# A change to a kernel

A Trainium2 kernel in Tile for eight cores. Each change is traced through the code before it is run; then its result is given, and at the end why.

## The inputs

From the reference program:

~~~python
kernel_name = 'mk_seq_postln_d1_jaxref_r4_c9b5e2'
~~~

The reference program's inputs, by name, type and shape, before any split over the cores:

~~~text
L0_attn_x: bfloat16 [8, 2048, 256]
L0_attn_Wq: bfloat16 [256, 256]
L0_attn_bq: bfloat16 [256]
L0_attn_Wk: bfloat16 [256, 256]
L0_attn_bk: bfloat16 [256]
L0_attn_Wv: bfloat16 [256, 256]
L0_attn_bv: bfloat16 [256]
L0_attn_Wo: bfloat16 [256, 256]
L0_attn_bo: bfloat16 [256]
L0_attn_rw: bfloat16 [16, 16, 64]
L0_ffn_Wg: bfloat16 [256, 1024]
L0_ffn_bg: bfloat16 [1024]
L0_ffn_Wu: bfloat16 [256, 1024]
L0_ffn_bu: bfloat16 [1024]
L0_ffn_Wd: bfloat16 [1024, 256]
L0_ffn_bd: bfloat16 [256]
L0_ffn_Wq: bfloat16 [256, 512]
L0_ffn_keys: bfloat16 [4, 64, 2, 64]
L0_ffn_down_embed: bfloat16 [1024, 256]
L0_ffn_up_embed: bfloat16 [1024, 256]
~~~

## The kernel

This version passes the check below.

~~~python
import concourse.bass as bass
import concourse.tile as tile
from concourse import mybir
from concourse.masks import make_identity
F32 = mybir.dt.float32
BF16 = mybir.dt.bfloat16
I32 = mybir.dt.int32
ALU = mybir.AluOpType
ACTF = mybir.ActivationFunctionType
AX = mybir.AxisListType
def input_shard_spec():
    return {"L0_attn_x": (("core_a", "core_b", "hbm"), None, None)}
def kernel(tc: tile.TileContext, ins: dict, outs: list) -> None:
    nc = tc.nc
    out = outs[0][:]
    x_in = ins["L0_attn_x"][:]
    A = lambda n: ins["L0_attn_" + n][:]
    Fi = lambda n: ins["L0_ffn_" + n][:]
    V, S, P, T = nc.vector, nc.scalar, nc.gpsimd, nc.tensor
    EPS = 1e-6
    LNEPS = 1e-5
    from contextlib import ExitStack
    with ExitStack() as st:
        pool = lambda name, bufs: st.enter_context(tc.sbuf_pool(name=name, bufs=bufs))
        psum = lambda name, bufs: st.enter_context(tc.psum_pool(name=name, bufs=bufs))
        cp = pool("const", 1)
        p2 = pool("p2", 2)
        pa_st = ExitStack()
        pa = pa_st.enter_context(tc.sbuf_pool(name="pa", bufs=1))
        pa3 = pa_st.enter_context(tc.sbuf_pool(name="pa3", bufs=3))
        ps_mm = psum("ps_mm", 4)
        ps_sm = psum("ps_sm", 2)
        ps_g = psum("ps_g", 2)
        MM = lambda: ps_mm.tile([128, 512], F32, name="mm", tag="mm")
        x_sb = pa.tile([128, 16, 256], BF16, name="x_sb")
        xv = x_in[0].rearrange("(p t) d -> p t d", t=16)
        wk = cp.tile([128, 2, 256], BF16, name="wk")
        wv = cp.tile([128, 2, 256], BF16, name="wv")
        wq = cp.tile([128, 2, 256], BF16, name="wq")
        wo = cp.tile([128, 2, 256], BF16, name="wo")
        rwl = pa.tile([128, 2, 64], BF16, name="rwl")
        brow = cp.tile([128, 2, 256], BF16, name="brow")
        bcol_in = pa.tile([32, 128], BF16, name="bcol_in")
        wg = cp.tile([128, 2, 1024], BF16, name="wg")
        wu = cp.tile([128, 2, 1024], BF16, name="wu")
        de = pa.tile([128, 8, 256], BF16, name="de")
        ue = cp.tile([128, 8, 256], BF16, name="ue")
        wd = cp.tile([128, 8, 256], BF16, name="wd")
        wfq = pa.tile([128, 2, 4, 2, 64], BF16, name="wfq")
        keys = pa.tile([128, 2, 128], BF16, name="keys")
        ident = cp.tile([128, 128], BF16, name="ident")
        make_identity(nc, ident[:])
        bvb = pa.tile([128, 256], BF16, name="bvb")
        V.memset(brow[:], 0.0)
        w2 = lambda a: a.rearrange("(c p) e -> p c e", p=128)
        vec = lambda a: a.rearrange("(c p) -> c p", p=128)
        ld = nc.sync.dma_start
        ld2 = nc.scalar.dma_start
        ld(out=x_sb[:, 0:4, :], in_=xv[:, 0:4, :])
        ld2(out=wk[:], in_=w2(A("Wk")))
        ld(out=bcol_in[18:20, :], in_=vec(A("bk")))
        ld2(out=bcol_in[16:18, :], in_=vec(A("bq")))
        ld(out=x_sb[:, 4:8, :], in_=xv[:, 4:8, :])
        ld2(out=rwl[:], in_=A("rw").rearrange("(c h) e f -> (h e) c f", c=2))
        ld(out=wv[:], in_=w2(A("Wv")))
        ld2(out=bcol_in[0:8, :], in_=vec(Fi("bg")))
        ld2(out=bcol_in[8:16, :], in_=vec(Fi("bu")))
        ld(out=x_sb[:, 8:12, :], in_=xv[:, 8:12, :])
        ld(out=wq[:], in_=w2(A("Wq")))
        ld(out=x_sb[:, 12:16, :], in_=xv[:, 12:16, :])
        ld(out=bvb[:], in_=A("bv").partition_broadcast(128))
        ld(out=wo[:], in_=w2(A("Wo")))
        ld(out=brow[0:1, 0, :], in_=A("bo").unsqueeze(0))
        ld(out=brow[0:1, 1, :], in_=Fi("bd").unsqueeze(0))
        ld(out=keys[:], in_=w2(Fi("keys").rearrange("h k p n -> (h k) (p n)")))
        for dc in range(2):
            src = Fi("Wq")[dc * 128:(dc + 1) * 128, :].rearrange("d (p h n) -> d p h n", p=2, h=4)
            for pp in range(2):
                ld(out=wfq[:, dc, :, pp, :], in_=src[:, pp])
        ld(out=de[:], in_=w2(Fi("down_embed")))
        ld(out=wg[:], in_=w2(Fi("Wg")))
        ld(out=wu[:], in_=w2(Fi("Wu")))
        ld(out=wd[:], in_=w2(Fi("Wd")))
        ld(out=ue[:], in_=w2(Fi("up_embed")))
        hm_i = cp.tile([128, 8], I32, name="hm_i")
        P.iota(hm_i[:], [[-16, 8]], base=0, channel_multiplier=1)
        hm1 = cp.tile([128, 8], BF16, name="hm1")
        hm = cp.tile([128, 8], BF16, name="hm")
        V.tensor_scalar(out=hm1[:], in0=hm_i[:], scalar1=0.0, scalar2=None, op0=ALU.is_ge)
        V.scalar_tensor_tensor(out=hm[:], in0=hm_i[:], scalar=15.0, in1=hm1[:], op0=ALU.is_le, op1=ALU.mult)
        rwb = cp.tile([128, 2, 8, 64], BF16, name="rwb")
        for c in range(2):
            V.tensor_tensor(out=rwb[:, c], in0=rwl[:, c].unsqueeze(1).to_broadcast([128, 8, 64]),
                            in1=hm[:].unsqueeze(2).to_broadcast([128, 8, 64]), op=ALU.mult)
        rwf = rwb[:].rearrange("p c h f -> p c (h f)")
        ones0 = cp.tile([128, 128], BF16, name="ones0")
        P.memset(ones0[:], 0.0)
        P.memset(ones0[0:1, :], 1.0)
        epsc = cp.tile([128, 128], BF16, name="epsc")
        P.memset(epsc[:], EPS)
        kvm = cp.tile([128, 8, 34], BF16, name="kvm")
        P.memset(kvm[:], 0.0)
        P.memset(kvm[0:64, :, 0:16], 1.0)
        P.memset(kvm[0:64, :, 32:33], 1.0)
        P.memset(kvm[64:128, :, 16:32], 1.0)
        P.memset(kvm[64:128, :, 33:34], 1.0)
        kio = cp.tile([128, 512], I32, name="kio")
        P.iota(kio[:], [[0, 8], [1, 64]], base=0, channel_multiplier=0)
        iotaJ = cp.tile([128, 128, 2], BF16, name="iotaJ")
        P.iota(iotaJ[:], [[1, 128], [0, 2]], base=0, channel_multiplier=0, allow_small_or_imprecise_dtypes=True)
        iota8 = cp.tile([128, 8, 32], BF16, name="iota8")
        P.iota(iota8[:], [[1, 8], [0, 32]], base=0, channel_multiplier=0, allow_small_or_imprecise_dtypes=True)
        tokm = cp.tile([128, 4, 32], BF16, name="tokm")
        P.memset(tokm[:], 0.0)
        for q in range(4):
            P.memset(tokm[32 * q:32 * q + 32, q, :], 1.0)
        mhalf = cp.tile([128, 4], F32, name="mhalf")
        P.memset(mhalf[:], -0.5)
        bct = ps_sm.tile([128, 32], BF16, name="bct", tag="sm")
        T.transpose(bct[:, 0:20], bcol_in[0:20, :], ident[0:20, 0:20])
        bcol = cp.tile([128, 20], F32, name="bcol")
        V.tensor_copy(out=bcol[:], in_=bct[:, 0:20])
        BG = lambda c: bcol[:, c:c + 1]
        BU = lambda c: bcol[:, 8 + c:9 + c]
        BQ = lambda m: bcol[:, 16 + m:17 + m]
        BK = lambda m: bcol[:, 18 + m:19 + m]
        onec = cp.tile([128, 1], BF16, name="onec")
        P.memset(onec[:], 1.0)
        xT = cp.tile([128, 2, 2048], BF16, name="xT")
        vext = pa.tile([128, 16, 8, 34], BF16, name="vext")
        P.memset(vext[:, :, :, 32:34], 1.0)
        kv = ps_g.tile([128, 8, 34], F32, name="kv", tag="g")
        xs = ps_g.tile([128, 2], F32, name="xs", tag="g")
        def make_q(b):
            bs = slice(b * 512, b * 512 + 512)
            qT = p2.tile([128, 2, 512], BF16, name="qT")
            for m in range(2):
                pp = MM()
                for dc in range(2):
                    T.matmul(pp[:], wq[:, dc, m * 128:m * 128 + 128], xT[:, dc, bs], start=dc == 0, stop=dc == 1)
                S.activation(out=qT[:, m, :], in_=pp[:], func=ACTF.Identity, bias=BQ(m), scale=1.0)
            qp = p2.tile([128, 8, 512], BF16, name="qp")
            for m in range(2):
                pps = [MM() for _ in range(4)]
                for r in range(4):
                    rs_ = slice(32 * r, 32 * r + 32)
                    T.matmul(pps[r][:], rwf[rs_, m, r * 128:r * 128 + 128], qT[rs_, m, :], start=True, stop=True)
                for r in range(4):
                    S.activation(out=qp[:, m * 4 + r, :], in_=pps[r][:], func=ACTF.Relu)
            return qp
        for b in range(4):
            bs = slice(b * 512, b * 512 + 512)
            tp = ps_sm.tile([128, 2, 512], BF16, name="tp", tag="sm")
            for t in range(4):
                for dc in range(2):
                    T.transpose(tp[:, dc, t * 128:t * 128 + 128], x_sb[:, 4 * b + t, dc * 128:dc * 128 + 128], ident[:])
            V.tensor_copy(out=xT[:, :, bs], in_=tp[:])
            kT = pa3.tile([128, 2, 512], BF16, name="kT")
            for m in range(2):
                kp_ = MM()
                for dc in range(2):
                    T.matmul(kp_[:], wk[:, dc, m * 128:m * 128 + 128], xT[:, dc, bs], start=dc == 0, stop=dc == 1)
                S.activation(out=kT[:, m, :], in_=kp_[:], func=ACTF.Identity, bias=BK(m), scale=1.0)
            for t2 in range(2):
                vp = MM()
                for u in range(2):
                    tt = 4 * b + 2 * t2 + u
                    for dc in range(2):
                        T.matmul(vp[:, u * 256:u * 256 + 256], xT[:, dc, tt * 128:tt * 128 + 128], wv[:, dc, :],
                                 start=dc == 0, stop=dc == 1)
                tt0 = 4 * b + 2 * t2
                S.activation(out=vext[:, tt0:tt0 + 2, :, 0:32].rearrange("p t a b -> p (t a) b"),
                             in_=vp[:].rearrange("p (a b) -> p a b", b=32), func=ACTF.Copy)
                kpt = pa3.tile([128, 2, 2, 4, 128], BF16, name="kpt")
                pps = [MM() for _ in range(4)]
                for u in range(2):
                    for m in range(2):
                        for r in range(4):
                            rs_ = slice(32 * r, 32 * r + 32)
                            c0 = (u * 2 + m) * 128
                            t0 = (2 * t2 + u) * 128
                            T.matmul(pps[r][:, c0:c0 + 128], kT[rs_, m, t0:t0 + 128],
                                     rwf[rs_, m, r * 128:r * 128 + 128], start=True, stop=True)
                for r in range(4):
                    o = kpt[:, :, :, r, :].rearrange("p u m f -> p (u m) f")
                    i = pps[r][:].rearrange("p (a f) -> p a f", f=128)
                    if r < 2:
                        V.tensor_scalar(out=o, in0=i, scalar1=0.0, scalar2=None, op0=ALU.max)
                    else:
                        S.activation(out=o, in_=i, func=ACTF.Relu)
                for u in range(2):
                    tt = tt0 + u
                    for pr in range(8):
                        T.matmul(kv[:, pr, :], kpt[:, u, pr // 4, pr % 4, :], vext[:, tt, pr, :],
                                 start=(tt == 0 and pr == 0), stop=False, skip_group_check=True)
                    for dc in range(2):
                        T.matmul(xs[:, dc:dc + 1], x_sb[:, tt, dc * 128:dc * 128 + 128], onec[:],
                                 start=(tt == 0 and dc == 0), stop=(tt == 15), skip_group_check=True)
        qp0 = make_q(0)
        xse = pa.tile([128, 2, 128], BF16, name="xse")
        V.tensor_scalar(out=xse[:], in0=xs[:].unsqueeze(2).to_broadcast([128, 2, 128]), scalar1=EPS, scalar2=None, op0=ALU.mult)
        for dc in range(2):
            T.matmul(kv[:, :, 0:32], xse[:, dc, :], wv[:, dc, :], start=False, stop=dc == 1, skip_group_check=True)
        ksm = pa.tile([128, 8], F32, name="ksm")
        V.tensor_scalar(out=ksm[:], in0=kv[:, :, 32], scalar1=EPS * 2048, scalar2=None, op0=ALU.add)
        t1 = pa.tile([128, 8, 32], F32, name="t1")
        V.tensor_tensor(out=t1[:], in0=bvb[:].rearrange("p (a b) -> p a b", b=32),
                        in1=ksm[:].unsqueeze(2).to_broadcast([128, 8, 32]), op=ALU.mult)
        kvf = pa.tile([128, 8, 34], F32, name="kvf")
        V.tensor_tensor(out=kvf[:, :, 0:32], in0=kv[:, :, 0:32], in1=t1[:], op=ALU.add)
        V.tensor_copy(out=kvf[:, :, 32:34], in_=ksm[:].unsqueeze(2).to_broadcast([128, 8, 2]))
        kvb = cp.tile([128, 8, 34], BF16, name="kvb")
        V.tensor_tensor(out=kvb[:], in0=kvf[:], in1=kvm[:], op=ALU.mult)
        deT = cp.tile([128, 2, 1024], BF16, name="deT")
        for dc in range(2):
            tp = ps_sm.tile([128, 8, 128], BF16, name="tp2", tag="sm")
            for c in range(8):
                T.transpose(tp[:, c, :], de[:, c, dc * 128:dc * 128 + 128], ident[:])
            V.tensor_copy(out=deT[:, dc, :], in_=tp[:].rearrange("p a b -> p (a b)"))
        keyT = cp.tile([128, 2, 128], BF16, name="keyT")
        tp = ps_sm.tile([128, 2, 128], BF16, name="tp3", tag="sm")
        for c in range(2):
            T.transpose(tp[:, c, :], keys[:, c, :], ident[:])
        V.tensor_copy(out=keyT[:], in_=tp[:])
        wfqT = pa.tile([128, 4, 256], BF16, name="wfqT")
        tp = ps_sm.tile([128, 4, 256], BF16, name="tp4", tag="sm")
        for h in range(4):
            for dc in range(2):
                T.transpose(tp[:, h, dc * 128:dc * 128 + 128], wfq[:, dc, h].rearrange("d p n -> d (p n)"), ident[:])
        V.tensor_copy(out=wfqT[:], in_=tp[:])
        wsim = cp.tile([128, 2, 512], BF16, name="wsim")
        for dc in range(2):
            for pp in range(2):
                wp = MM()
                for h in range(4):
                    T.matmul(wp[:, h * 64:h * 64 + 64], wfqT[pp * 64:pp * 64 + 64, h, dc * 128:dc * 128 + 128],
                             keyT[pp * 64:pp * 64 + 64, h // 2, (h % 2) * 64:(h % 2) * 64 + 64], start=True, stop=True)
                S.copy(out=wsim[:, dc, pp * 256:pp * 256 + 256], in_=wp[:, 0:256])
        dp = st.enter_context(tc.tile_pool(name="land", bufs=1, space=bass.MemoryType.DRAM))
        every = [dp.tile([8, 128, 1024], BF16, name="every%d" % b) for b in range(3)]
        lastland = [cp.tile([128, 8, 256], BF16, name="ll%d" % t) for t in range(4)]
        pa_st.close()
        p3 = st.enter_context(tc.sbuf_pool(name="p3", bufs=3, reuse_waits="tile"))
        def ln_tile(yp, dst):
            bst = p3.tile([128, 6], F32, name="bst")
            V.bn_stats(out=bst[:], in_=yp)
            mv = p3.tile([128, 2], F32, name="mv")
            V.bn_aggr(out=mv[:], in_=bst[:])
            sd = p3.tile([128, 1], F32, name="sd")
            V.tensor_scalar(out=sd[:], in0=mv[:, 1:2], scalar1=LNEPS, scalar2=None, op0=ALU.add)
            rs = p3.tile([128, 1], F32, name="rs")
            P.tensor_tensor(out=rs[:], in0=sd[:], in1=mhalf[:, 0:1], op=ALU.pow)
            nm = p3.tile([128, 1], F32, name="nm")
            V.scalar_tensor_tensor(out=nm[:], in0=mv[:, 0:1], scalar=-1.0, in1=rs[:], op0=ALU.mult, op1=ALU.mult)
            S.activation(out=dst, in_=yp, func=ACTF.Identity, scale=rs[:], bias=nm[:])
        def stage1(b, qp):
            ob = p2.tile([128, 4, 256], BF16, name="obf")
            for t in range(4):
                at = ps_sm.tile([128, 8, 34], F32, name="at", tag="sm")
                T.matmul(at[:], epsc[:], kvb[:], start=True, stop=False, skip_group_check=True)
                for pr in range(8):
                    T.matmul(at[:, pr, :], qp[:, pr, t * 128:t * 128 + 128], kvb[:, pr, :], start=False, stop=pr == 7,
                             skip_group_check=True)
                nr = p3.tile([128, 8, 2], F32, name="nr")
                V.tensor_scalar(out=nr[:], in0=at[:, :, 32:34], scalar1=EPS, scalar2=None, op0=ALU.add)
                rn = p3.tile([128, 8, 2], F32, name="rn")
                V.reciprocal(out=rn[:], in_=nr[:])
                V.tensor_tensor(out=ob[:, t, :].rearrange("p (a h d) -> p a h d", a=8, h=2),
                                in0=at[:, :, 0:32].rearrange("p a (h d) -> p a h d", h=2),
                                in1=rn[:].unsqueeze(3).to_broadcast([128, 8, 2, 16]), op=ALU.mult)
            oT = p2.tile([128, 2, 512], BF16, name="oT")
            x1 = p2.tile([128, 4, 256], BF16, name="x1")
            x1T = p2.tile([128, 2, 512], BF16, name="x1T")
            for t in range(4):
                ts = slice(t * 128, t * 128 + 128)
                gs = slice(b * 512 + t * 128, b * 512 + t * 128 + 128)
                tp = ps_sm.tile([128, 2, 128], BF16, name="tpo", tag="sm")
                for dc in range(2):
                    T.transpose(tp[:, dc, :], ob[:, t, dc * 128:dc * 128 + 128], ident[:])
                S.copy(out=oT[:, :, ts], in_=tp[:])
                yp = MM()
                yp = yp[:, 0:256]
                T.matmul(yp, ones0[:], brow[:, 0, :], start=True, stop=False)
                for dc in range(2):
                    T.matmul(yp[:, dc * 128:dc * 128 + 128], xT[:, dc, gs], ident[:], start=False, stop=False)
                for dc in range(2):
                    T.matmul(yp, oT[:, dc, ts], wo[:, dc, :], start=False, stop=dc == 1)
                ln_tile(yp, x1[:, t, :])
                tp = ps_sm.tile([128, 2, 128], BF16, name="tpo", tag="sm")
                for dc in range(2):
                    T.transpose(tp[:, dc, :], x1[:, t, dc * 128:dc * 128 + 128], ident[:])
                S.copy(out=x1T[:, :, ts], in_=tp[:])
            return x1T
        def topk(b, x1T):
            tv = p2.tile([128, 2, 16, 8], F32, name="tv")
            for t in range(4):
                sp = ps_sm.tile([128, 512], F32, name="sim", tag="sm")
                for dc in range(2):
                    T.matmul(sp[:], x1T[:, dc, t * 128:t * 128 + 128], wsim[:, dc, :], start=dc == 0, stop=dc == 1)
                pk = p3.tile([128, 512], I32, name="pk")
                V.scalar_tensor_tensor(out=pk[:], in0=sp[:].bitcast(I32), scalar=-64, in1=kio[:],
                                       op0=ALU.bitwise_and, op1=ALU.bitwise_or)
                pkf = pk[:].bitcast(F32)
                for pp in range(2):
                    for h in range(4):
                        V.max(out=tv[:, pp, t * 4 + h, :], in_=pkf[:, (pp * 4 + h) * 64:(pp * 4 + h) * 64 + 64])
            ti = p2.tile([128, 2, 16, 8], I32, name="ti")
            V.tensor_scalar(out=ti[:], in0=tv[:].bitcast(I32), scalar1=63, scalar2=None, op0=ALU.bitwise_and)
            cv = p2.tile([128, 16, 20], F32, name="cv")
            ci = p2.tile([128, 16, 20], F32, name="ci")
            cj = p2.tile([128, 16, 20], I32, name="cj")
            segs = [(0, 1, 8, 0), (1, 2, 4, 8), (2, 4, 2, 12), (4, 8, 1, 16)]
            for (a0, a1, nb, off) in segs:
                na = a1 - a0
                shp = [128, 16, na, nb]
                o4 = lambda tl: tl[:, :, off:off + na * nb].rearrange("p g (a b) -> p g a b", a=na)
                xa = lambda tl: tl[:, 0, :, a0:a1].unsqueeze(3).to_broadcast(shp)
                yb = lambda tl: tl[:, 1, :, 0:nb].unsqueeze(2).to_broadcast(shp)
                V.tensor_tensor(out=o4(cv), in0=xa(tv), in1=yb(tv), op=ALU.add)
            tx = p2.tile([128, 16, 8], F32, name="tx")
            P.tensor_scalar(out=tx[:], in0=ti[:, 0], scalar1=64.0, scalar2=None, op0=ALU.mult)
            ty = p2.tile([128, 16, 8], F32, name="ty")
            P.tensor_copy(out=ty[:], in_=ti[:, 1])
            for (a0, a1, nb, off) in segs:
                na = a1 - a0
                shp = [128, 16, na, nb]
                P.tensor_tensor(out=ci[:, :, off:off + na * nb].rearrange("p g (a b) -> p g a b", a=na),
                                in0=tx[:, :, a0:a1].unsqueeze(3).to_broadcast(shp),
                                in1=ty[:, :, 0:nb].unsqueeze(2).to_broadcast(shp), op=ALU.add)
            P.tensor_scalar(out=cj[:], in0=ci[:], scalar1=1023.0, scalar2=None, op0=ALU.min)
            cpk = p2.tile([128, 16, 20], I32, name="cpk")
            V.scalar_tensor_tensor(out=cpk[:], in0=cv[:].bitcast(I32), scalar=-1024, in1=cj[:],
                                   op0=ALU.bitwise_and, op1=ALU.bitwise_or)
            sel = p2.tile([128, 16, 8], F32, name="sel")
            for g in range(16):
                V.max(out=sel[:, g, :], in_=cpk[:, g, :].bitcast(F32))
            df = p2.tile([128, 16, 8], F32, name="df")
            V.tensor_tensor(out=df[:], in0=sel[:], in1=sel[:, :, 0:1].to_broadcast([128, 16, 8]), op=ALU.subtract)
            ex = p2.tile([128, 16, 8], F32, name="ex")
            S.activation(out=ex[:], in_=df[:], func=ACTF.Exp)
            sm = p2.tile([128, 16], F32, name="smx")
            V.tensor_reduce(out=sm[:], in_=ex[:], axis=AX.X, op=ALU.add)
            rc = p2.tile([128, 16], F32, name="rc")
            V.reciprocal(out=rc[:], in_=sm[:])
            pb = p2.tile([128, 16, 8], BF16, name="pb")
            V.tensor_tensor(out=pb[:], in0=ex[:], in1=rc[:].unsqueeze(2).to_broadcast([128, 16, 8]), op=ALU.mult)
            li = p2.tile([128, 128], I32, name="li")
            V.tensor_scalar(out=li[:], in0=sel[:].rearrange("p a b -> p (a b)").bitcast(I32), scalar1=127, scalar2=None,
                            op0=ALU.bitwise_and)
            hi = p2.tile([128, 128], I32, name="hi")
            V.tensor_scalar(out=hi[:], in0=sel[:].rearrange("p a b -> p (a b)").bitcast(I32), scalar1=7, scalar2=7,
                            op0=ALU.logical_shift_right, op1=ALU.bitwise_and)
            lb = p2.tile([128, 128], BF16, name="lb")
            V.tensor_copy(out=lb[:], in_=li[:])
            hb = p2.tile([128, 128], BF16, name="hb")
            V.tensor_copy(out=hb[:], in_=hi[:])
            lT = p2.tile([128, 4, 32], BF16, name="lT")
            hT = p2.tile([128, 4, 32], BF16, name="hT")
            pT = p2.tile([128, 4, 32], BF16, name="pT")
            V.transpose(lT[:].rearrange("p a b -> p (a b)"), lb[:])
            V.transpose(hT[:].rearrange("p a b -> p (a b)"), hb[:])
            V.transpose(pT[:].rearrange("p a b -> p (a b)"), pb[:].rearrange("p a b -> p (a b)"))
            return lT, hT, pT
        def onehots(t, lT, hT, pT):
            Y = p3.tile([128, 16, 128, 2], BF16, name="Y")
            V.tensor_tensor(out=Y[:], in0=lT[:, t, :].rearrange("p (a b) -> p a b", b=2).unsqueeze(2).to_broadcast([128, 16, 128, 2]),
                            in1=iotaJ[:].unsqueeze(1).to_broadcast([128, 16, 128, 2]), op=ALU.is_equal)
            X = p3.tile([128, 8, 32], BF16, name="X")
            V.tensor_tensor(out=X[:], in0=hT[:, t, :].unsqueeze(1).to_broadcast([128, 8, 32]), in1=iota8[:], op=ALU.is_equal)
            pm = p3.tile([128, 4, 32], BF16, name="pm")
            P.tensor_tensor(out=pm[:], in0=pT[:, t, :].unsqueeze(1).to_broadcast([128, 4, 32]), in1=tokm[:], op=ALU.mult)
            XP = p3.tile([128, 8, 4, 32], BF16, name="XP")
            P.tensor_tensor(out=XP[:], in0=X[:].unsqueeze(2).to_broadcast([128, 8, 4, 32]),
                            in1=pm[:].unsqueeze(1).to_broadcast([128, 8, 4, 32]), op=ALU.mult)
            return Y, XP
        def stage3(b, x1T, ids):
            hid = p2.tile([128, 8, 512], BF16, name="hid")
            Sz = p2.tile([128, 8, 512], BF16, name="Sz")
            for c in range(8):
                cs_ = slice(c * 128, c * 128 + 128)
                gp = MM()
                for dc in range(2):
                    T.matmul(gp[:], wg[:, dc, cs_], x1T[:, dc, :], start=dc == 0, stop=dc == 1)
                sg = p3.tile([128, 512], BF16, name="sg")
                S.activation(out=sg[:], in_=gp[:], func=ACTF.Silu, bias=BG(c), scale=1.0)
                up = MM()
                for dc in range(2):
                    T.matmul(up[:], wu[:, dc, cs_], x1T[:, dc, :], start=dc == 0, stop=dc == 1)
                us = p3.tile([128, 512], BF16, name="us")
                S.activation(out=us[:], in_=up[:], func=ACTF.Identity, bias=BU(c), scale=1.0)
                P.tensor_tensor(out=hid[:, c, :], in0=us[:], in1=sg[:], op=ALU.mult)
                zp = MM()
                for dc in range(2):
                    T.matmul(zp[:], deT[:, dc, cs_], x1T[:, dc, :], start=dc == 0, stop=dc == 1)
                S.activation(out=Sz[:, c, :], in_=zp[:], func=ACTF.Silu)
            Szv = Sz[:].rearrange("p c (t q h s) -> p c t q h s", t=4, q=4, h=2)
            ot = p2.tile([128, 4, 256], BF16, name="ot")
            for t in range(4):
                Y, XP = onehots(t, *ids)
                Pt = p2.tile([128, 8, 4, 2, 16], BF16, name="Pt")
                for hh in range(2):
                    G = ps_g.tile([128, 8, 4, 16], F32, name="G", tag="g")
                    for s in range(16):
                        g = hh * 16 + s
                        T.matmul(G[:, :, :, s], Y[:, g // 2, :, g % 2], XP[:, :, :, g], start=True, stop=True)
                    V.tensor_tensor(out=Pt[:, :, :, hh, :], in0=G[:], in1=Szv[:, :, t, :, hh, :], op=ALU.mult)
                ts = slice(t * 128, t * 128 + 128)
                yp = MM()
                yp = yp[:, 0:256]
                T.matmul(yp, ones0[:], brow[:, 1, :], start=True, stop=False)
                for dc in range(2):
                    T.matmul(yp[:, dc * 128:dc * 128 + 128], x1T[:, dc, ts], ident[:], start=False, stop=False)
                for c in range(8):
                    T.matmul(yp, hid[:, c, ts], wd[:, c, :], start=False, stop=False)
                for c in range(8):
                    T.matmul(yp, Pt[:, c].rearrange("p q h s -> p (q h s)"), ue[:, c, :], start=False, stop=c == 7)
                ln_tile(yp, ot[:, t, :])
            grp = [list(range(8))]
            if b < 3:
                with tc.collective(replica_groups=grp, shared_outs=[every[b][:]], sems=1) as cc:
                    (recv,) = cc.sems
                    inc = cc.remote_dma_broadcast_einops(every[b][:], ot[:].rearrange("p t d -> p (t d)"), remote_sem=recv,
                                                         repeat="R p f -> S R p f")
                    cc.wait_inc(recv, inc, acquire=[every[b][:]])
                ld(out=out.rearrange("r (p t) d -> r p t d", t=16)[:, :, 4 * b:4 * b + 4, :].rearrange("r p t d -> r p (t d)"),
                   in_=every[b][:])
            else:
                with tc.collective(replica_groups=grp, shared_outs=[l[:] for l in lastland], sems=4) as cc:
                    for t in range(4):
                        inc = cc.remote_dma_broadcast_einops(lastland[t][:], ot[:, t, :], remote_sem=cc.sems[t],
                                                             repeat="R p f -> S p R f")
                        cc.wait_inc(cc.sems[t], inc, acquire=[lastland[t][:]])
                for t in range(4):
                    ld(out=out.rearrange("r (p t) d -> p r t d", t=16)[:, :, 4 * b + t, :], in_=lastland[t][:])
        prev = None
        for b in range(4):
            x1T = stage1(b, qp0 if b == 0 else make_q(b))
            yx = topk(b, x1T)
            if prev is not None:
                stage3(*prev)
            prev = (b, x1T, yx)
        stage3(*prev)
~~~

## The check

Each version is built for the chip and then run in the instruction-level simulator with its race detector on. The run must end, and the outputs must be finite and agree with the reference within bounds. A version can fail by a data race, a semaphore race, a deadlock, NaN or inf, wrong values, a read of memory that it has not written, or a refusal by the build. The simulator fills memory that was never written with NaN and refuses most reads of bytes that still belong to an earlier tile. Tile gives a tile its slot at its first write; tiles of one tag take their slots in the order in which the code first writes them, while other ready work may be reordered; a deadlock over slots is found when the kernel is built.

## Change 1, to the kernel above

~~~diff
--- before.py
+++ after.py
@@ -28,10 +28,12 @@
         pa_st = ExitStack()
         pa = pa_st.enter_context(tc.sbuf_pool(name="pa", bufs=1))
         pa3 = pa_st.enter_context(tc.sbuf_pool(name="pa3", bufs=3))
-        ps_mm = psum("ps_mm", 4)
+        ps_mm = psum("ps_mm", 3)
+        ps_y = psum("ps_y", 2)
         ps_sm = psum("ps_sm", 2)
-        ps_g = psum("ps_g", 2)
+        ps_g = psum("ps_g", 1)
         MM = lambda: ps_mm.tile([128, 512], F32, name="mm", tag="mm")
+        YY = lambda: ps_y.tile([128, 512], F32, name="yy", tag="yy")
         x_sb = pa.tile([128, 16, 256], BF16, name="x_sb")
         xv = x_in[0].rearrange("(p t) d -> p t d", t=16)
         wk = cp.tile([128, 2, 256], BF16, name="wk")
@@ -108,14 +110,14 @@
         P.iota(kio[:], [[0, 8], [1, 64]], base=0, channel_multiplier=0)
         iotaJ = cp.tile([128, 128, 2], BF16, name="iotaJ")
         P.iota(iotaJ[:], [[1, 128], [0, 2]], base=0, channel_multiplier=0, allow_small_or_imprecise_dtypes=True)
+        mhalf = cp.tile([128, 4], F32, name="mhalf")
+        P.memset(mhalf[:], -0.5)
         iota8 = cp.tile([128, 8, 32], BF16, name="iota8")
         P.iota(iota8[:], [[1, 8], [0, 32]], base=0, channel_multiplier=0, allow_small_or_imprecise_dtypes=True)
         tokm = cp.tile([128, 4, 32], BF16, name="tokm")
         P.memset(tokm[:], 0.0)
         for q in range(4):
             P.memset(tokm[32 * q:32 * q + 32, q, :], 1.0)
-        mhalf = cp.tile([128, 4], F32, name="mhalf")
-        P.memset(mhalf[:], -0.5)
         bct = ps_sm.tile([128, 32], BF16, name="bct", tag="sm")
         T.transpose(bct[:, 0:20], bcol_in[0:20, :], ident[0:20, 0:20])
         bcol = cp.tile([128, 20], F32, name="bcol")
@@ -129,8 +131,9 @@
         xT = cp.tile([128, 2, 2048], BF16, name="xT")
         vext = pa.tile([128, 16, 8, 34], BF16, name="vext")
         P.memset(vext[:, :, :, 32:34], 1.0)
-        kv = ps_g.tile([128, 8, 34], F32, name="kv", tag="g")
-        xs = ps_g.tile([128, 2], F32, name="xs", tag="g")
+        kvx = ps_g.tile([128, 276], F32, name="kvx", tag="g")
+        kv = kvx[:, 0:272].rearrange("p (a b) -> p a b", b=34)
+        xs = kvx[:, 272:274]
         def make_q(b):
             bs = slice(b * 512, b * 512 + 512)
             qT = p2.tile([128, 2, 512], BF16, name="qT")
@@ -140,13 +143,14 @@
                     T.matmul(pp[:], wq[:, dc, m * 128:m * 128 + 128], xT[:, dc, bs], start=dc == 0, stop=dc == 1)
                 S.activation(out=qT[:, m, :], in_=pp[:], func=ACTF.Identity, bias=BQ(m), scale=1.0)
             qp = p2.tile([128, 8, 512], BF16, name="qp")
-            for m in range(2):
-                pps = [MM() for _ in range(4)]
-                for r in range(4):
-                    rs_ = slice(32 * r, 32 * r + 32)
-                    T.matmul(pps[r][:], rwf[rs_, m, r * 128:r * 128 + 128], qT[rs_, m, :], start=True, stop=True)
-                for r in range(4):
-                    S.activation(out=qp[:, m * 4 + r, :], in_=pps[r][:], func=ACTF.Relu)
+            for pr in range(8):
+                m, r = pr // 4, pr % 4
+                pp = MM()
+                T.matmul(pp[:], rwf[:, m, r * 128:r * 128 + 128], qT[:, m, :], start=True, stop=True)
+                if b == 0 and r % 2:
+                    V.tensor_scalar(out=qp[:, pr, :], in0=pp[:], scalar1=0.0, scalar2=None, op0=ALU.max)
+                else:
+                    S.activation(out=qp[:, pr, :], in_=pp[:], func=ACTF.Relu)
             return qp
         for b in range(4):
             bs = slice(b * 512, b * 512 + 512)
@@ -157,12 +161,12 @@
             V.tensor_copy(out=xT[:, :, bs], in_=tp[:])
             kT = pa3.tile([128, 2, 512], BF16, name="kT")
             for m in range(2):
-                kp_ = MM()
+                kp_ = YY()
                 for dc in range(2):
                     T.matmul(kp_[:], wk[:, dc, m * 128:m * 128 + 128], xT[:, dc, bs], start=dc == 0, stop=dc == 1)
                 S.activation(out=kT[:, m, :], in_=kp_[:], func=ACTF.Identity, bias=BK(m), scale=1.0)
             for t2 in range(2):
-                vp = MM()
+                vp = YY()
                 for u in range(2):
                     tt = 4 * b + 2 * t2 + u
                     for dc in range(2):
@@ -171,34 +175,27 @@
                 tt0 = 4 * b + 2 * t2
                 S.activation(out=vext[:, tt0:tt0 + 2, :, 0:32].rearrange("p t a b -> p (t a) b"),
                              in_=vp[:].rearrange("p (a b) -> p a b", b=32), func=ACTF.Copy)
-                kpt = pa3.tile([128, 2, 2, 4, 128], BF16, name="kpt")
-                pps = [MM() for _ in range(4)]
-                for u in range(2):
-                    for m in range(2):
-                        for r in range(4):
-                            rs_ = slice(32 * r, 32 * r + 32)
-                            c0 = (u * 2 + m) * 128
-                            t0 = (2 * t2 + u) * 128
-                            T.matmul(pps[r][:, c0:c0 + 128], kT[rs_, m, t0:t0 + 128],
-                                     rwf[rs_, m, r * 128:r * 128 + 128], start=True, stop=True)
-                for r in range(4):
-                    o = kpt[:, :, :, r, :].rearrange("p u m f -> p (u m) f")
-                    i = pps[r][:].rearrange("p (a f) -> p a f", f=128)
-                    if r < 2:
-                        V.tensor_scalar(out=o, in0=i, scalar1=0.0, scalar2=None, op0=ALU.max)
-                    else:
-                        S.activation(out=o, in_=i, func=ACTF.Relu)
                 for u in range(2):
                     tt = tt0 + u
+                    kpt = pa3.tile([128, 2, 4, 128], BF16, name="kpt")
+                    for m in range(2):
+                        pp = MM()
+                        tk = (2 * t2 + u) * 128
+                        T.matmul(pp[:], kT[:, m, tk:tk + 128], rwf[:, m, :], start=True, stop=True)
+                        o = kpt[:, m].rearrange("p r f -> p (r f)")
+                        if m == 0 or tt % 8 == 0:
+                            V.tensor_scalar(out=o, in0=pp[:], scalar1=0.0, scalar2=None, op0=ALU.max)
+                        else:
+                            S.activation(out=o, in_=pp[:], func=ACTF.Relu)
                     for pr in range(8):
-                        T.matmul(kv[:, pr, :], kpt[:, u, pr // 4, pr % 4, :], vext[:, tt, pr, :],
+                        T.matmul(kv[:, pr, :], kpt[:, pr // 4, pr % 4, :], vext[:, tt, pr, :],
                                  start=(tt == 0 and pr == 0), stop=False, skip_group_check=True)
                     for dc in range(2):
                         T.matmul(xs[:, dc:dc + 1], x_sb[:, tt, dc * 128:dc * 128 + 128], onec[:],
-                                 start=(tt == 0 and dc == 0), stop=(tt == 15), skip_group_check=True)
+                                 start=False, stop=(tt == 15), skip_group_check=True)
         qp0 = make_q(0)
         xse = pa.tile([128, 2, 128], BF16, name="xse")
-        V.tensor_scalar(out=xse[:], in0=xs[:].unsqueeze(2).to_broadcast([128, 2, 128]), scalar1=EPS, scalar2=None, op0=ALU.mult)
+        V.tensor_scalar(out=xse[:], in0=xs.unsqueeze(2).to_broadcast([128, 2, 128]), scalar1=EPS, scalar2=None, op0=ALU.mult)
         for dc in range(2):
             T.matmul(kv[:, :, 0:32], xse[:, dc, :], wv[:, dc, :], start=False, stop=dc == 1, skip_group_check=True)
         ksm = pa.tile([128, 8], F32, name="ksm")
@@ -246,12 +243,11 @@
             V.bn_stats(out=bst[:], in_=yp)
             mv = p3.tile([128, 2], F32, name="mv")
             V.bn_aggr(out=mv[:], in_=bst[:])
-            sd = p3.tile([128, 1], F32, name="sd")
-            V.tensor_scalar(out=sd[:], in0=mv[:, 1:2], scalar1=LNEPS, scalar2=None, op0=ALU.add)
             rs = p3.tile([128, 1], F32, name="rs")
-            P.tensor_tensor(out=rs[:], in0=sd[:], in1=mhalf[:, 0:1], op=ALU.pow)
+            P.tensor_scalar(out=mv[:, 1:2], in0=mv[:, 1:2], scalar1=LNEPS, scalar2=None, op0=ALU.add)
+            P.tensor_tensor(out=rs[:], in0=mv[:, 1:2], in1=mhalf[:, 0:1], op=ALU.pow)
             nm = p3.tile([128, 1], F32, name="nm")
-            V.scalar_tensor_tensor(out=nm[:], in0=mv[:, 0:1], scalar=-1.0, in1=rs[:], op0=ALU.mult, op1=ALU.mult)
+            P.scalar_tensor_tensor(out=nm[:], in0=mv[:, 0:1], scalar=-1.0, in1=rs[:], op0=ALU.mult, op1=ALU.mult)
             S.activation(out=dst, in_=yp, func=ACTF.Identity, scale=rs[:], bias=nm[:])
         def stage1(b, qp):
             ob = p2.tile([128, 4, 256], BF16, name="obf")
@@ -278,13 +274,13 @@
                 for dc in range(2):
                     T.transpose(tp[:, dc, :], ob[:, t, dc * 128:dc * 128 + 128], ident[:])
                 S.copy(out=oT[:, :, ts], in_=tp[:])
-                yp = MM()
+                yp = YY()
                 yp = yp[:, 0:256]
-                T.matmul(yp, ones0[:], brow[:, 0, :], start=True, stop=False)
-                for dc in range(2):
-                    T.matmul(yp[:, dc * 128:dc * 128 + 128], xT[:, dc, gs], ident[:], start=False, stop=False)
-                for dc in range(2):
-                    T.matmul(yp, oT[:, dc, ts], wo[:, dc, :], start=False, stop=dc == 1)
+                for dc in range(2):
+                    T.matmul(yp, oT[:, dc, ts], wo[:, dc, :], start=dc == 0, stop=False)
+                T.matmul(yp, ones0[:], brow[:, 0, :], start=False, stop=False)
+                for dc in range(2):
+                    T.matmul(yp[:, dc * 128:dc * 128 + 128], xT[:, dc, gs], ident[:], start=False, stop=dc == 1)
                 ln_tile(yp, x1[:, t, :])
                 tp = ps_sm.tile([128, 2, 128], BF16, name="tpo", tag="sm")
                 for dc in range(2):
@@ -360,18 +356,23 @@
             V.transpose(lT[:].rearrange("p a b -> p (a b)"), lb[:])
             V.transpose(hT[:].rearrange("p a b -> p (a b)"), hb[:])
             V.transpose(pT[:].rearrange("p a b -> p (a b)"), pb[:].rearrange("p a b -> p (a b)"))
-            return lT, hT, pT
-        def onehots(t, lT, hT, pT):
+            X = p2.tile([128, 4, 8, 32], BF16, name="X")
+            V.tensor_tensor(out=X[:], in0=hT[:].unsqueeze(2).to_broadcast([128, 4, 8, 32]),
+                            in1=iota8[:].unsqueeze(1).to_broadcast([128, 4, 8, 32]), op=ALU.is_equal)
+            pm = p2.tile([128, 4, 4, 32], BF16, name="pm")
+            P.tensor_tensor(out=pm[:], in0=pT[:].unsqueeze(2).to_broadcast([128, 4, 4, 32]),
+                            in1=tokm[:].unsqueeze(1).to_broadcast([128, 4, 4, 32]), op=ALU.mult)
+            return lT, X, pm
+        def onehots(t, lT, X, pm):
             Y = p3.tile([128, 16, 128, 2], BF16, name="Y")
-            V.tensor_tensor(out=Y[:], in0=lT[:, t, :].rearrange("p (a b) -> p a b", b=2).unsqueeze(2).to_broadcast([128, 16, 128, 2]),
-                            in1=iotaJ[:].unsqueeze(1).to_broadcast([128, 16, 128, 2]), op=ALU.is_equal)
-            X = p3.tile([128, 8, 32], BF16, name="X")
-            V.tensor_tensor(out=X[:], in0=hT[:, t, :].unsqueeze(1).to_broadcast([128, 8, 32]), in1=iota8[:], op=ALU.is_equal)
-            pm = p3.tile([128, 4, 32], BF16, name="pm")
-            P.tensor_tensor(out=pm[:], in0=pT[:, t, :].unsqueeze(1).to_broadcast([128, 4, 32]), in1=tokm[:], op=ALU.mult)
+            lv = lT[:, t, :].rearrange("p (a b) -> p a b", b=2).unsqueeze(2)
+            for hh in range(2):
+                hs = slice(8 * hh, 8 * hh + 8)
+                V.tensor_tensor(out=Y[:, hs], in0=lv[:, hs].to_broadcast([128, 8, 128, 2]),
+                                in1=iotaJ[:].unsqueeze(1).to_broadcast([128, 8, 128, 2]), op=ALU.is_equal)
             XP = p3.tile([128, 8, 4, 32], BF16, name="XP")
-            P.tensor_tensor(out=XP[:], in0=X[:].unsqueeze(2).to_broadcast([128, 8, 4, 32]),
-                            in1=pm[:].unsqueeze(1).to_broadcast([128, 8, 4, 32]), op=ALU.mult)
+            V.tensor_tensor(out=XP[:], in0=X[:, t].unsqueeze(2).to_broadcast([128, 8, 4, 32]),
+                            in1=pm[:, t].unsqueeze(1).to_broadcast([128, 8, 4, 32]), op=ALU.mult)
             return Y, XP
         def stage3(b, x1T, ids):
             hid = p2.tile([128, 8, 512], BF16, name="hid")
@@ -405,13 +406,13 @@
                         T.matmul(G[:, :, :, s], Y[:, g // 2, :, g % 2], XP[:, :, :, g], start=True, stop=True)
                     V.tensor_tensor(out=Pt[:, :, :, hh, :], in0=G[:], in1=Szv[:, :, t, :, hh, :], op=ALU.mult)
                 ts = slice(t * 128, t * 128 + 128)
-                yp = MM()
+                yp = YY()
                 yp = yp[:, 0:256]
-                T.matmul(yp, ones0[:], brow[:, 1, :], start=True, stop=False)
+                for c in range(8):
+                    T.matmul(yp, hid[:, c, ts], wd[:, c, :], start=c == 0, stop=False)
+                T.matmul(yp, ones0[:], brow[:, 1, :], start=False, stop=False)
                 for dc in range(2):
                     T.matmul(yp[:, dc * 128:dc * 128 + 128], x1T[:, dc, ts], ident[:], start=False, stop=False)
-                for c in range(8):
-                    T.matmul(yp, hid[:, c, ts], wd[:, c, :], start=False, stop=False)
                 for c in range(8):
                     T.matmul(yp, Pt[:, c].rearrange("p q h s -> p (q h s)"), ue[:, c, :], start=False, stop=c == 7)
                 ln_tile(yp, ot[:, t, :])
~~~

### Trace

**Step 1. The hunks, in order.**
- Pools: `ps_mm` goes from 4 to 3, `ps_y` is new with 2, `ps_g` goes from 2 to 1, and tag `yy` is added.
- `mhalf` and its memset move earlier on the Pool queue.
- `kv` and `xs` become views of one tile `kvx` [128, 276] F32.
- `make_q`: one `MM()` per pair with full 128-row contraction; some evacuations move to Vector for b = 0.
- `kp_` and `vp` move to `YY()`.
- `kpt` shrinks to [128, 2, 4, 128], is made per u, and is filled by one 512-column matmul per m. `xs` loses its start flag.
- `xse` reads `xs` as a view.
- `ln_tile`: `sd` is gone, `mv[:, 1:2]` is updated in place, and `nm` moves to Pool.
- `stage1`: `yp` on tag `yy`, matmul order changed.
- `topk` builds `X` and `pm` in `p2` for all four t. `onehots` splits `Y` in two and makes `XP` on Vector.
- `stage3`: `yp` on tag `yy`, hid matmuls first.

**Step 2. PSUM banks.** Each pool has one tag, and each tile fits one bank: 3 + 2 + 2 + 1 = 8. `kvx` is 276 × 4 = 1104 bytes. G is 8·4·16·4 = 2048 bytes. The eight banks are exactly used, none over.

**Step 3. Does full contraction change the numbers?** `hm` is 1 where 0 ≤ p − 16h ≤ 15, and `rwb` is `rwl` times `hm`. For r = 1, columns 128..255 are heads 2 and 3, nonzero only on partitions 32..63. The other 96 rows add exact zeros of finite `qT` or `kT`. For keys, `rwf[:, m, :]` yields 512 columns in (r f) order, and `kpt[:, m].rearrange("p r f -> p (r f)")` receives them so. `kpt[:, pr // 4, pr % 4, :]` then picks pair pr. Values agree, and the row-tile question vanishes because all rows are used.

**Step 4. `xs` without a start flag.** At tt = 0, pr = 0 the kv matmul has start True. By the Trainium skill's PSUM page this clears the bits of the whole 2 KiB bank for the written quadrants; M = 128 covers all four. The tt = 0 matmuls for pr = 1..7 overwrite their clear columns. `xs` column 272 is clear, so dc = 0 overwrites; column 273 likewise for dc = 1. At tt = 1 to 15 they add. No second start enters the bank.

Could the scheduler put the `xs` matmul ahead of the clearing one? Its operands are ready sooner. But both write one bank of one tile, and two TensorE accesses to a bank keep queue order under Tile's bank tracking. The order holds.

**Step 5. Readers of `kvx`.** `xse` reads `xs` on Vector, so all earlier PE writes of the bank must finish. The two PE matmuls into `kv[:, :, 0:32]` use `xse`, so they follow that read. `ksm` and `kvf` read after them. No same-bank pair of engines is left unordered.

**Step 6. One slot for tag `g`.** The order is `kvx`, then G(t, 0), G(t, 1), and so on. `kvx` is last read by `kvf`, which needs nothing from a G. G(0,1) needs the Pt multiply of G(0,0), which needs `Sz`, ready before. No cycle forms; it only serialises.

**Step 7. Slots of `mm` and `yy`.** In `make_q` each `pp` is evacuated by itself, so three slots serve eight trips. In stage3, `gp`, `up` and `zp` each free after one activation. For `yy`, b = 0 takes `kp_` m = 0, `kp_` m = 1, then `vp`, which waits for the first bias activation. That needs only its own matmul. Later the order is stage1(1) t = 0..3, then stage3(0) t = 0..3. Stage3's `yp` t = 0 may be held while G runs; t = 1 may hold the other. Closing t = 0 needs Pt from topk(0) data, never a later `yy` tile. That ends the deadlock suspicion.

**Step 8. `ln_tile`.** `bn_aggr` writes both columns of `mv`. Pool adds LNEPS to column 1 in place, takes the power, and reads column 0 and `rs` for `nm`. All operands are SBUF F32 [128, 1], and Tile supplies the waits. `mhalf` is still written before use. The Trainium skill does not say whether Pool accepts `scalar_tensor_tensor`; a small refusal risk remains.

**Step 9. Stage1 accumulation.** `oT` dc = 0 starts over 256 columns; `oT` dc = 1, the bias row and the two identity halves add. The last half carries stop True, covering only columns 128..255, without `skip_group_check`. Would columns 0..127 be wrong? Stop has no hardware effect, so values are right. Whether the group check objects is not shown; the earlier form ended on a full-width stop. In stage3 the last matmul is full width.

**Step 10. Shapes in `topk` and `onehots`.** `X` is [4, 8, 32] from `hT` [4, 1, 32] and `iota8` [1, 8, 32]; `pm` is [4, 4, 32]. Each has at most three free dims. `lv[:, hs]` is [128, 8, 1, 2], broadcast to [128, 8, 128, 2]; both halves cover `Y`'s 16 rows. `X` of b and b − 1 live together in two slots, and topk(b+1) reuses the one stage3(b−1) has finished with.

**Step 11. SBUF, in bytes per partition with 32-byte padding.** `cp`: weights, `brow` and `ident` 21760; masks through `onec` to 28448; `xT` 36640; `kvb`, `deT`, `keyT`, `wsim` 43840; four landing tiles 60224. `p2`: 51328 before, plus 2048 for `X` and 1024 for `pm` = 54400, doubled 108800. `p3`: `bst`, `mv`, `rs`, `nm` 128; `nr`, `rn` 128; `pk` 2048; `Y` 8192; `XP` 2048; `sg`, `us` 2048: 14592, tripled 43776. Sum 212800. The limit is 224 − 16 = about 208 KiB. It only just fits; the earlier version left about 3,800 bytes. Any further reserved constants are not in the printed lines. `pa` plus `pa3`, about 41 KiB, stays under `p3`'s share.

**Step 12. Weighing.** No certain fault was found. The open risks are refusals: the tight SBUF sum, the half-width stop, and the Pool operand form. The riskiest new access is `xs` in the kv bank, closed by `start=(tt == 0 and pr == 0)` being ahead of it on the PE queue. The forecast is a pass, with a build refusal as the main alternative.

Verdict before the run: it passes the check (chance of passing: 73 in 100).

### Result

The version was refused by the build.

~~~text
ValueError: I-811: Engine Pool is invalid for TensorScalarPtr instruction. Must be DVE. A scalar_tensor_tensor runs only on the Vector engine (DVE), and the compiler refuses the program. Use nc.vector.scalar_tensor_tensor
~~~

## Trying a fix

Steps 8 and 12 left this open as a small refusal risk. The message's Pool and TensorScalarPtr are the `nm` line of `ln_tile`, which the change moved to `P.scalar_tensor_tensor`. It needs the Vector engine; the other printed `scalar_tensor_tensor` calls are already on `V`.

~~~diff
--- before.py
+++ after.py
@@ -248,5 +248,5 @@
             P.tensor_tensor(out=rs[:], in0=mv[:, 1:2], in1=mhalf[:, 0:1], op=ALU.pow)
             nm = p3.tile([128, 1], F32, name="nm")
-            P.scalar_tensor_tensor(out=nm[:], in0=mv[:, 0:1], scalar=-1.0, in1=rs[:], op0=ALU.mult, op1=ALU.mult)
+            V.scalar_tensor_tensor(out=nm[:], in0=mv[:, 0:1], scalar=-1.0, in1=rs[:], op0=ALU.mult, op1=ALU.mult)
             S.activation(out=dst, in_=yp, func=ACTF.Identity, scale=rs[:], bias=nm[:])
         def stage1(b, qp):
~~~

The `nm` line returns to the engine of the version that passed, with the same operands, and Tile orders it after Pool's write of `rs`. No tile or byte is added. What remains is what the refusal may have hidden: the SBUF sum, only just below the limit by step 11, and the half-width stop in `stage1`. Neither is certain to fail, so a pass is likelier. Chance of passing: 77 in 100.

The patched version passed the check.

The run confirms that engine Pool on the `nm` line was the only fault the check met; the patched version was not run on a chip. The patch cures it. It gives up the move of `nm` to Pool, while the LNEPS add and the power stay there. A `P.tensor_tensor` multiply followed by a `P.tensor_scalar` by −1 could perhaps have kept `nm` on Pool, but no run tried that.

## Why change 1 failed

The rule that decides the case comes from the builder: a `scalar_tensor_tensor` runs only on the Vector engine. No schedule, value or slot takes part. Before the change the same operation stood on `V`, and that choice of engine is what protected the line.

The trace in hindsight. Step 8 went wrong. It reached the line, "reads column 0 and `rs` for `nm`", checked memory, dtype and shape, and left the engine as "a small refusal risk". The operands were checked, while the operation's legality on Pool was left to chance, and step 12 then forecast a pass.

The printed code gave a hint before the run: every `scalar_tensor_tensor` in the passing kernel is on `V`, while the arithmetic on `P` uses forms such as `tensor_tensor` and `tensor_scalar`. That is a hint and no proof; the rule itself is the builder's.

The other two refusal risks are settled by the patched version, which has both and passed: the `stage1` group ending in a half-width `stop=dc == 1`, and the SBUF sum. Recounted, that sum is 60224 + 108800 + 43776 = 212800 bytes of about 208 KiB, as step 11 had it.

To carry over. When a change moves an instruction from Vector to Pool, check that Pool accepts that operation itself, besides its operands. A `scalar_tensor_tensor` must stay on Vector.
